# A change to a kernel

A Trainium2 kernel in raw Bass. Each change is traced through the code before it is run; then its result is given, and at the end why.

## The inputs

From the reference program:

~~~python
kernel_name = 'mk_macaron_d1_jaxref_r4_4f53df'
_drawn_inputs = setup_inputs
def setup_inputs(seed: int=0):
    np.random.seed(seed)
    _w = jnp.asarray
    def _L0_attn_setup():
        import jax, jax.numpy as jnp
        import numpy as np
        B, S, D, H, R = (8, 256, 256, 8, 32)
        DH = D // H
        def _lowrank(xh, U, V, b):
            t = jnp.einsum('bshd,hrd->bshr', xh, V)
            return jnp.einsum('bshr,hdr->bshd', t, U) + b
        key = jax.random.key(seed)
        ks = jax.random.split(key, 10)
        p = lambda k, shape: jax.random.normal(k, shape, dtype=jnp.float32) * 0.02
        return {'x': jax.random.normal(ks[0], (B, S, D), dtype=jnp.float32), 'Uq': p(ks[1], (H, DH, R)), 'Vq': p(ks[2], (H, R, DH)), 'bq': p(ks[3], (H, DH)), 'Uk': p(ks[4], (H, DH, R)), 'Vk': p(ks[5], (H, R, DH)), 'bk': p(ks[6], (H, DH)), 'Uv': p(ks[7], (H, DH, R)), 'Vv': p(ks[8], (H, R, DH)), 'bv': p(ks[9], (H, DH))}
    _L0_attn_in = _L0_attn_setup()
    def _L0_ffn_setup():
        import math
        import jax, jax.numpy as jnp
        import numpy as np
        B, T, D = (4, 1024, 256)
        H = 16
        HD = D // H
        CAP = int(1024 * 0.125)
        DFF = int(D * 4 * 2 / 3)
        EPS = 1e-06
        def rmsnorm(x, g):
            return x * jax.lax.rsqrt(jnp.mean(x * x, axis=-1, keepdims=True) + EPS) * g
        key = jax.random.key(seed)
        ks = jax.random.split(key, 9)
        s = lambda k, shape: jax.random.normal(k, shape, jnp.float32) * 0.02
        return {'x': jax.random.normal(ks[0], (B, T, D), jnp.float32), 'w_router': s(ks[1], (D,)), 'W_qkv': s(ks[2], (3 * D, D)), 'W_out': s(ks[3], (D, D)), 'g1': jnp.ones((D,), jnp.float32), 'g2': jnp.ones((D,), jnp.float32), 'W1': s(ks[4], (DFF, D)), 'W2': s(ks[5], (DFF, D)), 'W3': s(ks[6], (D, DFF))}
    _L0_ffn_in = _L0_ffn_setup()
    _d = {'L0_attn_x': _L0_attn_in['x'], 'L0_attn_Uq': _L0_attn_in['Uq'], 'L0_attn_Vq': _L0_attn_in['Vq'], 'L0_attn_bq': _L0_attn_in['bq'], 'L0_attn_Uk': _L0_attn_in['Uk'], 'L0_attn_Vk': _L0_attn_in['Vk'], 'L0_attn_bk': _L0_attn_in['bk'], 'L0_attn_Uv': _L0_attn_in['Uv'], 'L0_attn_Vv': _L0_attn_in['Vv'], 'L0_attn_bv': _L0_attn_in['bv'], 'L0_ffn_w_router': _L0_ffn_in['w_router'], 'L0_ffn_W_qkv': _L0_ffn_in['W_qkv'], 'L0_ffn_W_out': _L0_ffn_in['W_out'], 'L0_ffn_g1': _L0_ffn_in['g1'], 'L0_ffn_g2': _L0_ffn_in['g2'], 'L0_ffn_W1': _L0_ffn_in['W1'], 'L0_ffn_W2': _L0_ffn_in['W2'], 'L0_ffn_W3': _L0_ffn_in['W3']}
    _x0 = _d['L0_attn_x']
    _d['L0_attn_x'] = jax.random.normal(jax.random.fold_in(jax.random.key(seed), 1), (8, 2048, 256), dtype=_x0.dtype)
    del _x0
    return _d
def setup_inputs(seed=0):
    import zlib
    import numpy as np
    out = dict(_drawn_inputs(seed))
    spreads = {'L0_ffn_g1': (1.0, 0.6), 'L0_ffn_g2': (1.0, 0.6)}
    factors = {'L0_attn_Uq': 8.0,
     'L0_attn_Vq': 8.0,
     'L0_attn_bq': 8.0,
     'L0_attn_Uk': 8.0,
     'L0_attn_Vk': 8.0,
     'L0_attn_Uv': 8.0,
     'L0_attn_Vv': 8.0,
     'L0_attn_bv': 4.111,
     'L0_ffn_w_router': 8.0,
     'L0_ffn_W_qkv': 8.0,
     'L0_ffn_W_out': 8.0,
     'L0_ffn_W1': 8.0,
     'L0_ffn_W2': 8.0,
     'L0_ffn_W3': 8.0}
    for name, (base, spread) in spreads.items():
        noise = np.random.default_rng([zlib.crc32(name.encode()), seed]).standard_normal(out[name].shape)
        drawn = base * np.exp(spread * noise) if base else spread * noise
        out[name] = jnp.asarray(drawn.astype(out[name].dtype))
    for name, factor in factors.items():
        out[name] = (out[name] * factor).astype(out[name].dtype)
    return out
~~~

## The kernel

This version passes the check below. Parts that the changes do not touch are left out, as marked.

~~~python
from contextlib import ExitStack, contextmanager
import concourse.bass as bass
from concourse import mybir
P = 128
F32 = mybir.dt.float32
F32R = mybir.dt.float32r
U32 = mybir.dt.uint32
I32 = mybir.dt.int32
ALU = mybir.AluOpType
ACT = mybir.ActivationFunctionType
AX = mybir.AxisListType
B, S, D = 8, 2048, 256
T = S // P
H, DH = 8, 32
HG = P // DH
NG = H // HG
# ... lines 17 to 25 left out
    def __init__(self, engine, semaphore, base=0):
        self.engine, self.semaphore, self.base, self.n = engine, semaphore, base, 0
# ... lines 28 to 38 left out
def score_pass(nc, tag, x, add, w_router, y, scores):
# ... lines 40 to 43 left out
    ROWS = TG * P
    HALF = TG // 2
    OWN = 14
    with ExitStack() as ctx:
# ... lines 48 to 50 left out
        def sem(name):
            handle = nc.alloc_semaphore(f"{tag}_{name}")
            used.append(handle)
            return handle
        xb = sb("x", [P, NBUF, TG, D])
        ab = sb("add", [P, NBUF, TG, D]) if adding else None
# ... lines 57 to 64 left out
        ones = sb("ones", [P, P])
        ident = sb("ident", [P, P])
# ... lines 67 to 88 left out
        def _(sp):
            def load(b, half):
                k = b % NBUF
                rows = slice(b * ROWS + half * HALF * P, b * ROWS + (half + 1) * HALF * P)
                tiles = slice(half * HALF, (half + 1) * HALF)
                sp.dma_start(xb[:, k, tiles], x[rows, :].rearrange("(t p) d -> p t d", p=P)).then_inc(x_in[2 * k + half], 16)
# ... lines 95 to 107 left out
        def _(pool):
            nc.gpsimd.memset(ones[:], 1.0).then_inc(id_ready, 1)
# ... lines 110 to 122 left out
        def _(dve):
# ... lines 124 to 126 left out
            def affine_step(b, n):
# ... lines 128 to 147 left out
                elif n == 6:
                    dve.wait_ge(std_ready, b + 1)
                    nc.vector.reciprocal(v[7], v[6]).then_inc(dve_own, 1)
# ... lines 151 to 180 left out
            for b in range(GROUPS):
                k = b % NBUF
                for t in range(TG):
# ... lines 184 to 192 left out
                    nc.vector.tensor_tensor_reduce(out=junk[:, t % 4, :], in0=pw[:, 0:D], in1=xb[:, k, t, :],
                                                   scale=1.0, scalar=0.0, op0=ALU.mult, op1=ALU.add,
# ... lines 195 to 200 left out
        def _(act):
            act.wait_ge(w_in, 16)
            nc.scalar.copy(pw[:, 0:D], w[:]).then_inc(w_copied, 1)
            for b in range(GROUPS):
# ... lines 205 to 210 left out
                for half in range(2):
                    for t in range(half * HALF, half * HALF + HALF):
                        last = nc.scalar.activation(yb[:, k, t, :], xb[:, k, t, :], ACT.Identity,
                                                    scale=sm[:, k, 0, t:t + 1], bias=sm[:, k, 1, t:t + 1])
                    last.then_inc(y_half_done, 1)
                    act.wait_ge(y_half_done, 2 * b + half + 1)
                    rows = slice(b * ROWS + half * HALF * P, b * ROWS + (half + 1) * HALF * P)
# ... lines 218 to 220 left out
            nc.scalar.copy(sT[:], pt[:]).then_inc(sT_done, 1)
# ... lines 222 to 227 left out
        def _(pe):
            pe.wait_ge(id_ready, 2)
            pe.wait_ge(scores_done, GROUPS)
            nc.tensor.transpose(pt[:], sall[:].rearrange("p b t -> p (b t)"), ident[:]).then_inc(transposed, 1)
class FfnWeights:
    COUNT = 8 * 16
    def __init__(self, nc, tag, ctx, w_qkvT, w_outT, g1, g2, w1T, w2T, w3T):
        NC = D // P
# ... lines 236 to 238 left out
        self.tiles = (sb("wqkv", [P, NC, 3 * D]), sb("wout", [P, NC, D]), sb("w1", [P, NC, DFF]),
                      sb("w2", [P, NC, DFF]), sb("w3", [P, DFF_TILES, D]), sb("gain", [P, 2, NC]))
# ... lines 241 to 256 left out
class Factors:
# ... lines 258 to 262 left out
        self.tiles = (sb("facV", [P, 3, NG, P]), sb("facU", [P, 3, NG, P]), sb("bias", [P, 2, NG]), sb("vb", [P, D]))
# ... lines 264 to 271 left out
    def load(self, queue):
# ... lines 273 to 275 left out
        for n, (u, vt) in enumerate(lowrank):
            for h in range(H):
                r = (h % HG) * DH
                queue.dma_start(facV[r:r + DH, n, h // HG, r:r + DH], vt[h]).then_inc(self.loaded, 16)
                queue.dma_start(facU[r:r + DH, n, h // HG, r:r + DH], u[h]).then_inc(self.loaded, 16)
# ... lines 281 to 283 left out
def pick_tokens(nc, tag, scores, picked, weights):
    QUARTERS = 4
    Q = B * QUARTERS
    L = S // QUARTERS
    with ExitStack() as ctx:
# ... lines 289 to 291 left out
        def sem(name):
            handle = nc.alloc_semaphore(f"{tag}_{name}")
            used.append(handle)
            return handle
# ... lines 296 to 299 left out
        ones = sb("ones", [Q, Q])
        ident = sb("ident", [Q, Q])
# ... lines 302 to 310 left out
        before = sb("before", [P, 2, Q])
# ... lines 312 to 341 left out
        def _(pool):
            nc.gpsimd.memset(ones[:], 1.0).then_inc(consts, 1)
# ... lines 344 to 353 left out
        def _(dve):
            nc.vector.memset(before[:], 0.0).then_inc(zeroed, 1)
            own = Chain(dve, own_done)
            dve.wait_ge(loaded, 16)
            for r in range(CAP // 8):
                eight = slice(8 * r, 8 * r + 8)
                own.step(nc.vector.max(top[:, eight], sc[:]))
                if r == CAP // 8 - 1:
                    dve.sem_inc(tops_done, 1)
# ... lines 363 to 373 left out
            for b in range(B):
                first, end = b * QUARTERS, (b + 1) * QUARTERS
                for q in range(first, end):
                    for side, lists, op in ((0, (first, q), ALU.is_ge), (1, (q + 1, end), ALU.is_gt)):
# ... lines 378 to 381 left out
                        nc.vector.tensor_scalar(
                            junk[:, n % 4, 0:(lists[1] - lists[0]) * CAP],
                            all_top[:, lists[0]:lists[1], :].rearrange("p q c -> p (q c)"), topT[:, q:q + 1], None,
                            op, ALU.add, accum_out=before[:, side, q:q + 1]).then_inc(counted, 1)
# ... lines 386 to 398 left out
        def _(pe):
# ... lines 400 to 403 left out
            nc.tensor.transpose(pt[:, 1, :], indexf[:], ident[:]).then_inc(transposed, 1)
# ... lines 405 to 412 left out
def routed_ffn(nc, tag, x, add, picked, weights, y, factors=None):
    adding = add is not None
    NB = 4
    ROUNDS = B // NB
    NC = D // P
# ... lines 418 to 420 left out
    with ExitStack() as ctx:
# ... lines 422 to 424 left out
        def sem(name):
            handle = nc.alloc_semaphore(f"{tag}_{name}")
            used.append(handle)
            return handle
# ... lines 429 to 431 left out
        ones = sb("ones", [P, P])
        zeros = sb("zeros", [P, P])
        ident = sb("ident", [P, P])
# ... lines 435 to 453 left out
        oT = sb("oT", [P, NC, NB, P])
# ... lines 455 to 484 left out
        exp_done = sem("exp_done")
# ... lines 486 to 490 left out
        pv_done = sem("pv_done")
# ... lines 492 to 522 left out
        def _(pool):
            for i in range(ROUNDS):
                for b in range(i * NB, i * NB + NB):
                    rows = bass.IndirectOffsetOnAxis(ap=picked[:, b:b + 1], axis=0)
# ... lines 527 to 569 left out
        def _(dve):
# ... lines 571 to 611 left out
            for i in range(ROUNDS):
# ... lines 613 to 631 left out
                def normalize(s):
                    dve.wait_ge(exp_done, at(s))
                    nc.vector.reciprocal(rowsum[:, s], rowsum[:, s]).then_inc(recip_done, 1)
# ... lines 635 to 645 left out
                for s in range(NB):
                    o = ps[:, BANK_O + s % 2, :].rearrange("p (g two t) -> p two g t", g=NC, two=2)
                    dve.wait_ge(pv_done, at(s))
# ... lines 649 to 651 left out
                for s in range(NB):
# ... lines 653 to 656 left out
                    own.step(nc.vector.tensor_tensor_reduce(out=sq[:, s, :], in0=xr[:, s, :], in1=xr[:, s, :],
                                                            scale=1.0, scalar=0.0, op0=ALU.mult, op1=ALU.add,
# ... lines 659 to 684 left out
        def _(act):
# ... lines 686 to 700 left out
            for i in range(ROUNDS):
# ... lines 702 to 704 left out
                for g in range(NC):
                    nc.scalar.activation(hT[:, g].rearrange("p s t -> p (s t)"), ps[:, BANK_H + g, :], ACT.Copy,
                                         scale=gain[:, 0, g:g + 1]).then_inc(hT_done, 1)
# ... lines 708 to 710 left out
                for g in range(NC):
                    nc.scalar.copy(qT[:, g].rearrange("p s t -> p (s t)"), ps[:, BANK_Q + g, :]).then_inc(qT_copied, 1)
# ... lines 713 to 715 left out
                for s in range(NB):
# ... lines 717 to 720 left out
                    last.then_inc(exp_done, 1)
                for s in range(NB):
                    for half in range(2):
                        act.wait_ge(probs_turned, (i * NB + s) * 2 + half + 1)
                        if s >= 2 and half == 0:
                            act.wait_ge(pv_done, at(s - 2))
# ... lines 727 to 735 left out
                for g in range(NC):
                    nc.scalar.activation(hT[:, g].rearrange("p s t -> p (s t)"), ps[:, BANK_H2 + g, :], ACT.Copy,
                                         scale=gain[:, 1, g:g + 1]).then_inc(h2T_done, 1)
# ... lines 739 to 746 left out
        def _(pe):
            pe.wait_ge(weights_in, WEIGHTS)
            pe.wait_ge(consts, 6)
            for i in range(ROUNDS):
# ... lines 751 to 759 left out
                for which, bank in ((1, BANK_K), (0, BANK_Q)):
                    for g in range(NC):
                        for c in range(NC):
                            last = nc.tensor.matmul(ps[:, bank + g, :], wqkv[:, c, which * D + g * P:which * D + (g + 1) * P],
# ... lines 764 to 785 left out
                for s in range(NB):
                    pe.wait_ge(dve_probs_done, at(s))
                    pe.wait_ge(pool_probs_done, at(s))
                    for half in range(2):
                        if s > 0 or half > 0:
                            pe.wait_ge(probsT_copied, (i * NB + s) * 2 + half)
                        for j in range(GH):
                            last = nc.tensor.transpose(ps[:, BANK_PT + j // 4, (j % 4) * P:(j % 4 + 1) * P],
                                                       att[:, s, half * GH + j, :], ident[:])
# ... lines 795 to 806 left out
                    last.then_inc(pv_done, 1)
                for s in range(NB):
                    pe.wait_ge(oT_done, at(s))
                    for c in range(NC):
                        last = nc.tensor.matmul(ps[:, BANK_W + s, 0:D], oT[:, c, s, :],
                                                wout[:, c, :], start=(c == 0), stop=(c == NC - 1))
                    last.then_inc(proj_done, 1)
                for s in range(NB):
                    pe.wait_ge(h2_done, at(s))
                    for g in range(NC):
                        last = nc.tensor.transpose(ps[:, BANK_H2 + g, s * P:(s + 1) * P],
                                                   hn[:, at(s) - 1, g * P:(g + 1) * P], ident[:])
# ... lines 819 to 844 left out
def project(nc, tag, x, factors, qk, v_dram):
    with ExitStack() as ctx:
# ... lines 847 to 849 left out
        def sem(name):
            handle = nc.alloc_semaphore(f"{tag}_{name}")
            used.append(handle)
            return handle
# ... lines 854 to 856 left out
        facV, facU, bias, vb = factors.tiles
        w = sb("w", [P, 3, NG, P])
        ones = sb("ones", [P, P])
        ident = sb("ident", [P, P])
# ... lines 861 to 893 left out
        def _(pool):
            nc.gpsimd.memset(ones[:], 1.0).then_inc(consts, 1)
            pool.wait_ge(consts, 1)
            nc.gpsimd.affine_select(out=ident[:], in_=ones[:], compare_op=ALU.is_equal, fill=0.0, base=0,
# ... lines 898 to 924 left out
        def _(dve):
# ... lines 926 to 929 left out
            def statistics(k, loads, tiles):
                dve.wait_ge(x_in[k], loads * 16)
                for t in tiles:
                    nc.vector.bn_stats(stats[:, k, t, :], xb[:, k, t, :]).then_inc(stats_done, 1)
            def variances(b, k, first_batch=False):
# ... lines 935 to 937 left out
                if not first_batch:
# ... lines 939 to 946 left out
            def scales(b, k):
# ... lines 948 to 950 left out
                own.step(nc.vector.reciprocal(c[5], c[4]))
# ... lines 952 to 958 left out
            variances(0, 0, first_batch=True)
# ... lines 960 to 990 left out
        def _(act):
# ... lines 992 to 995 left out
            def normal(b, k, n):
                if n == 0:
                    act.wait_ge(affine_ready, b + 1)
                for t in range(n * TQ, (n + 1) * TQ):
                    nc.scalar.activation(xb[:, k, t, :], xb[:, k, t, :], ACT.Identity,
                                         scale=sm[:, k, 6, t:t + 1], bias=sm[:, k, 7, t:t + 1]).then_inc(xh_done, 1)
            roots(0, 0)
            normal(0, 0, 0)
            def pair(i, last_pair=False):
                for k in range(2):
                    b = i * 2 + k
                    for n in range(NQ):
                        at = b * NQ + n
                        act.wait_ge(turned, at + 1)
                        for g in range(NG):
                            nc.scalar.copy(xT[:, n % 2, g, :], pT[:, g, :]).then_inc(xT_copied, 1)
# ... lines 1012 to 1016 left out
                        elif k == 0 or not last_pair:
# ... lines 1018 to 1029 left out
        def _(pe):
# ... lines 1031 to 1039 left out
            def turn(b, k, n):
                for t in range(TQ):
                    if t == 0 or n == 0:
                        pe.wait_ge(xh_done, b * T + n * TQ + TQ)
                    for g in range(NG):
                        last = nc.tensor.transpose(pT[:, g, t * P:(t + 1) * P],
                                                   xb[:, k, n * TQ + t, g * P:(g + 1) * P], ident[:])
                last.then_inc(turned, 1)
            turn(0, 0, 0)
            def pair(i, last_pair=False):
                for k in range(2):
                    b = i * 2 + k
                    for n in range(NQ):
# ... lines 1053 to 1060 left out
                        elif k == 0 or not last_pair:
# ... lines 1062 to 1065 left out
                                last = nc.tensor.matmul(pv[:, t // 2, (t % 2) * D + g * P:(t % 2) * D + (g + 1) * P],
                                                        xT[:, n % 2, g, t * P:(t + 1) * P], w[:, 2, g, :],
                                                        start=True, stop=True)
                        last.then_inc(v_done, 1)
            with pe.Fori(0, B // 2 - 1) as i:
                pair(i)
# ... lines 1072 to 1103 stand in the diff
    NC = S // P
    QT = UQ // P
    TILES = NC * HG
    FOURS = TILES // HG
    BU = NG * NU
    HI_AT = (0, DH, 2 * DH, 3 * DH)
    SHIFT_AT = (3 * DH, 3 * DH, 3 * DH, 2 * DH)
    LAST_ROW = (3 * DH + 1, 3 * DH + 1, 3 * DH + 1, 4 * DH)
    HI_ROWS = ((0, 0, 1), (DH, 1, 2), (2 * DH, 2, 3), (3 * DH, 3, 4))
    Q_LO_ROWS = ((DH, 0, 1), (0, 1, 4))
    K_LO_ROWS = ((2 * DH, 0, 2), (DH, 2, 4))
# ... lines 1115 to 1128 stand in the diff
        return max(pool_chunks.index(c), 1)
    with ExitStack() as ctx:
        used = ctx.enter_context(cleared_semaphores(nc))
        def sb(name, shape, dt=F32):
            return ctx.enter_context(nc.sbuf_tensor(f"{tag}_{name}", shape, dt))
        def psum(name, shape):
            return ctx.enter_context(nc.psum_tensor(f"{tag}_{name}", shape, F32))
        def sem(name):
            handle = nc.alloc_semaphore(f"{tag}_{name}")
            used.append(handle)
            return handle
        qs = sb("qs", [P, NQB, HG, UQ], F32R)
        ks = sb("ks", [P, NG, HG, S], F32R)
        v = sb("v", [P, NG, NC, P])
        probs = sb("probs", [P, RING, HG, UQ])
        pool_sum = sb("pool_sum", [P, 2, HG, UQ])
        max_copy = sb("max_copy", [P, 2, 512])
        part_max = sb("part_max", [P, HG, QT, QT])
        neg_max = sb("neg_max", [P, HG * QT])
        max_row = sb("max_row", [HG * QT, P], F32R)
        ones = sb("ones", [P, P])
        ident = sb("ident", [P, P])
        oT = sb("oT", [P, UQ])
        zT = sb("zT", [P, UQ])
        rz = sb("rz", [P, QT, HG])
        o = sb("o", [P, 2, QT, HG, DH])
# ... lines 1155 to 1161 stand in the diff
        q_in = [sem(f"q_in{n}") for n in range(NQB)]
        k_in = [sem(f"k_in{n}") for n in range(NG)]
        v_in = [sem(f"v_in{n}") for n in range(NG)]
        load_turn = sem("load_turn")
        max_scores = sem("max_scores")
        max_copied = sem("max_copied")
        three_max_done = sem("three_max_done")
        part_max_done = sem("part_max_done")
        neg_max_done = sem("neg_max_done")
        max_turned = sem("max_turned")
        max_row_done = sem("max_row_done")
        max_in = sem("max_in")
        scores = sem("scores")
# ... lines 1175 to 1181 stand in the diff
        zT_done = sem("zT_done")
        z_turned = sem("z_turned")
        rz_done = sem("rz_done")
        o_turned = sem("o_turned")
        o_done = sem("o_done")
# ... lines 1187 to 1189 left out
        def _(sp):
            def load_q(b, un):
                g, u, k = un // NU, un % NU, (b * BU + un) % NQB
                src = qk[bass.ds(b, 1)].rearrange("a part g (h d) s -> part g d (a h) s", h=HG)
                cols = slice(u * UQ, (u + 1) * UQ)
                for to, first, end in HI_ROWS:
                    sp.dma_start(qs[to:to + DH, k, first:end].bitcast(F32), src[0, g, :, first:end, cols]
                                 ).then_inc(q_in[k], 16)
                for to, first, end in Q_LO_ROWS:
                    sp.dma_start(qs[to:to + DH, k, first:end].bitcast(F32), src[1, g, :, first:end, cols]
                                 ).then_inc(q_in[k], 16)
                for to, first, end in K_LO_ROWS:
                    sp.dma_start(qs[to:to + DH, k, first:end].bitcast(F32), src[0, g, :, first:end, cols]
                                 ).then_inc(q_in[k], 16)
            K_PIECES = [(part, *piece) for part, rows in ((0, HI_ROWS), (0, Q_LO_ROWS), (1, K_LO_ROWS)) for piece in rows]
            def load_k(b, g, pieces):
                src = qk[bass.ds(b, 1)].rearrange("a part g (h d) s -> part g d (a h) s", h=HG)
                for part, to, first, end in pieces:
                    sp.dma_start(ks[to:to + DH, g, first:end].bitcast(F32), src[part, NG + g, :, first:end]
                                 ).then_inc(k_in[g], 16)
            def load_v(b, g, half):
                first = half * NC // 2
                sp.dma_start(v[:, g, first:first + NC // 2],
                             v_dram[bass.ds(b * S + first * P, S // 2), g * P:(g + 1) * P]
# ... lines 1214 to 1218 left out
            def row_of_max(unit, un):
                sp.wait_ge(max_row_done, unit + 1)
                for first, end in ((0, HG - 1), (HG - 1, HG)):
                    to = SHIFT_AT[first]
                    sp.dma_start(qs[to:to + 1, unit % NQB, first:end].bitcast(F32)
                                 .rearrange("a h (t q) -> a (h t) q", q=P),
                                 max_row[first * QT:end * QT].bitcast(F32)).then_inc(max_in, 16)
            def store(unit, b, un):
                g, u = un // NU, un % NU
                sp.wait_ge(o_done, unit + 1)
                sp.sem_inc(load_turn, 1)
# ... lines 1230 to 1235 left out
            row_of_max(0, 0)
            def batch(b, first_batch=False, last=False):
                for un in range(BU):
                    unit = b * BU + un
                    if un + 2 < BU or not last:
                        sp.wait_ge(scores, unit * TILES)
                        sp.sem_inc(load_turn, 1)
                        load_q(b + (un + 2) // BU, (un + 2) % BU)
                    ahead = not first_batch if un < NU else not last
                    to_load = (b if un < NU else b + 1, 1 if un < NU else 0)
                    u = un % NU
                    if u == 0 and ahead:
                        sp.wait_ge(pv_done, unit * NC)
                        sp.sem_inc(load_turn, 1)
                    if u < NU - 1 and ahead:
                        load_k(*to_load, K_PIECES[3 * u:3 * u + 1])
                    elif ahead:
                        load_v(*to_load, 0)
                    if un > 0:
                        store(unit - 1, b, un - 1)
                    elif not first_batch:
                        store(unit - 1, b - 1, BU - 1)
                    if u < NU - 1 and ahead:
                        load_k(*to_load, K_PIECES[3 * u + 1:3 * u + 2])
                    elif ahead:
                        load_v(*to_load, 1)
                    if un + 1 < BU or not last:
                        row_of_max(unit + 1, un + 1)
                    if u < NU - 2 and ahead:
                        load_k(*to_load, K_PIECES[3 * u + 2:3 * u + 3])
                if last:
                    store(b * BU + BU - 1, b, BU - 1)
            batch(0, first_batch=True)
            for b in range(1, B - 1):
                batch(b)
            batch(B - 1, last=True)
            for k in range(2):
                sp.wait_ge(o_out[k], B * BU // 2 * 16)
        @block.gpsimd
        def _(pool):
            nc.gpsimd.memset(ones[:], 1.0).then_inc(consts, 1)
            pool.wait_ge(consts, 1)
            nc.gpsimd.affine_select(out=ident[:], in_=ones[:], compare_op=ALU.is_equal, fill=0.0, base=0,
                                    pattern=[[-1, P]], channel_multiplier=1).then_inc(consts, 1)
            pool.wait_ge(consts, 2)
            pool.wait_ge(zero_rows, 2)
# ... lines 1282 to 1321 stand in the diff
            nc.vector.memset(ks[odd_one, :, HG - 1].bitcast(F32), 0.0).then_inc(zero_rows, 1)
            nc.vector.memset(qs[odd_one, :, HG - 1].bitcast(F32), 0.0).then_inc(zero_rows, 1)
            def part_max_of(unit, n, first_unit=False):
                if n == 0 and not first_unit:
                    dve.wait_ge(neg_max_done, unit)
                t, c = divmod(n, QT)
# ... lines 1328 to 1331 left out
                if n == FOURS - 1:
                    dve.wait_ge(three_max_done, unit * FOURS + FOURS)
                    dve.wait_ge(part_max_done, unit * FOURS + FOURS)
                    if not first_unit:
                        dve.wait_ge(max_turned, unit)
                    nc.vector.tensor_reduce(neg_max[:], part_max[:].rearrange("p h t c -> p (h t) c"), AX.X, ALU.max,
# ... lines 1338 to 1344 stand in the diff
            for n in range(MAX_LEAD):
                part_max_of(1, n)
            def batch(b, first_batch=False, last=False):
                def normalize(prev, un_close):
                    k = (un_close - 1) % 2
                    dve.wait_ge(rz_done, prev + 1)
                    dve.wait_ge(o_turned, prev + 1)
# ... lines 1352 to 1358 stand in the diff
                    carry = un > 0 or not first_batch
                    for i in range(NCYC):
                        if carry and i == CLOSE_IN:
                            invert(unit - 1)
                        if carry and i == NORM_IN:
                            normalize(unit - 1, un)
                        ahead = un + 1 + (i + MAX_LEAD) // FOURS
                        if ahead < BU or not last:
                            part_max_of(unit + ahead - un, (i + MAX_LEAD) % FOURS)
                if last:
                    invert(b * BU + BU - 1)
                    normalize(b * BU + BU - 1, BU)
            batch(0, first_batch=True)
            for b in range(1, B - 1):
                batch(b)
            batch(B - 1, last=True)
        @block.scalar
        def _(act):
            def copy_max(unit, n, first_unit=False):
                act.wait_ge(max_scores, unit * FOURS + n + 1)
# ... lines 1379 to 1392 stand in the diff
                for un in range(BU):
                    unit = b * BU + un
                    carry = un > 0 or not first_batch
                    def free(c):
                        before, k = divmod(unit * NC + c - RING, NC)
# ... lines 1398 to 1408 stand in the diff
                            act.wait_ge(o_turned, n - 1)
                        nc.scalar.copy(oT[:], ps_acc[:]).then_inc(oT_done, 1)
                    def copy_z(n):
# ... lines 1412 to 1431 stand in the diff
                                copy_max(unit + ahead - un, (c + MAX_LEAD) % FOURS)
                if last:
                    copy_acc(b * BU + BU)
                    copy_z(b * BU + BU)
            batch(0, first_batch=True)
            for b in range(1, B - 1):
                batch(b)
            batch(B - 1, last=True)
        @block.tensor
        def _(pe):
            def scores_for_max(unit, un, n, first_unit=False):
                t, c = divmod(n, QT)
                if n >= 1 or not first_unit:
                    pe.wait_ge(three_max_done, unit * FOURS + n)
                    pe.wait_ge(max_copied, unit * FOURS + n)
                for h in range(HG):
                    rows = slice(HI_AT[h], HI_AT[h] + DH)
# ... lines 1449 to 1464 stand in the diff
            def batch(b, first_batch=False, last=False):
                for un in range(BU):
                    unit = b * BU + un
                    carry = un > 0 or not first_batch
                    turns = un + 1 < BU or not last
                    g, u = un // NU, un % NU
                    def pv(n, k, c):
                        if c == 0 and carry:
                            pe.wait_ge(oT_done, n)
                        for h in range(HG):
                            last = nc.tensor.matmul(ps_acc[h * DH:(h + 1) * DH, :],
                                                    v[:, k // NU, c, h * DH:(h + 1) * DH], probs[:, slot(n, c), h],
# ... lines 1477 to 1524 stand in the diff
                        n = (n + MAX_LEAD) % FOURS
                        if ahead >= BU and last:
                            return
                        if n == 0:
                            pe.wait_ge(q_in[(b * BU + ahead) % NQB], ((b * BU + ahead) // NQB + 1) * LOADS)
                            if ahead % NU == 0:
                                pe.wait_ge(k_in[ahead // NU % NG], (b + ahead // BU + 1) * LOADS)
                        scores_for_max(unit + ahead - un, ahead, n)
                    if u == 0:
                        pe.wait_ge(v_in[g], b * 32 + 32)
                    pe.wait_ge(max_in, unit * 32 + 32)
                    for i in range(NCYC):
                        j = i * PER_CYC
# ... lines 1538 to 1545 stand in the diff
                        elif carry:
                            pe.wait_ge(exp_done, unit * TILES)
                            pv(unit - 1, (un - 1) % BU, NC - 1)
                        if carry and i == CLOSE_IN:
                            close_z(unit - 1, (un - 1) % BU)
                        if carry and i == NORM_IN:
# ... lines 1552 to 1554 left out
                        if carry and i == CLOSE_IN:
                            turn_z(unit)
                        max_four(i)
                if last:
                    pe.wait_ge(exp_done, (b * BU + BU) * TILES)
                    pv(b * BU + BU - 1, BU - 1, NC - 1)
                    close_z(b * BU + BU - 1, BU - 1)
                    turn_z(b * BU + BU)
                    turn_o(b * BU + BU)
            batch(0, first_batch=True)
            for b in range(1, B - 1):
                batch(b)
            batch(B - 1, last=True)
def macaron_block(nc, x, qU, qVt, qb, kU, kVt, kb, vU, vVt, vb, w_router, w_qkvT, w_outT, g1, g2, w1T, w2T, w3T,
# ... lines 1569 to 1575 left out
    with nc.sbuf_tensor("picked", [P, B], U32) as picked:
# ... lines 1577 to 1590 left out
def kernel(L0_attn_x, L0_attn_Uq, L0_attn_Vq, L0_attn_bq, L0_attn_Uk, L0_attn_Vk, L0_attn_bk, L0_attn_Uv, L0_attn_Vv,
# ... lines 1592 to 1612 left out
    args = [nc.dram_tensor(f"in_{n}", a.shape, mybir.dt.from_np(a.dtype), kind="ExternalInput").ap()
            for n, a in arrays.items()]
    out = nc.dram_tensor("out", [B * S, D], F32, kind="ExternalOutput").ap()
    macaron_block(nc, *args, out)
    result = run_bass_kernel_spmd(nc, [{f"in_{n}": a for n, a in arrays.items()}], core_ids=[0])
    return result.results[0]["out"].reshape(B, S, D)
~~~

## The check

Each version is built for the chip and then run in the instruction-level simulator with its race detector on. The run must end, and the outputs must be finite and agree with the reference within bounds. A version can fail by a data race, a semaphore race, a deadlock, NaN or inf, wrong values, a read of memory that it has not written, or a refusal by the build. The simulator fills memory that was never written with NaN and refuses most reads of bytes that still belong to an earlier tile. The race detector takes semaphore waits and drains, with what follows from them, as order. Queue order serves between TensorE's matmuls and transposes, except in the row-tile case below; on another engine it does not order a compute instruction's write after an earlier compute instruction's read, whatever the distance. It also counts as data races, when nothing orders them, two engines on one PSUM bank and 32-partition quadrant, reads included; two matmuls from different row tiles of one tiling mode into one bank and quadrant; and two Pool instructions in which different Q7 cores both read or both write the same 16 partitions, the cores being counted from each operand's start partition. A wait on an engine's compute instruction covers its earlier compute instructions. Most reads of SBUF or PSUM bytes last written under another tensor's name are refused, padding included.

## Change 1, to the kernel above

~~~diff
--- before.py
+++ after.py
@@ -1072,32 +1072,32 @@
             pair(B // 2 - 1, last_pair=True)
 NCYC = 16
 MAX_LEAD = 4
-RAW_CHUNKS = (14, 15)
-DMA_PAIRS = ((2, 3), (4, 5), (6, 7), (8, 9), (10, 11), (12, 13))
-DMA_BEFORE_ADD = (1, 1, 2, 3, 4, 5)
-POOL_CHUNKS = (0, 1, 2, 4, 6, 8, 10, 12)
-CLOSE_IN = 5
-NORM_IN = 6
+DMA_PAIRS = ((2, 3), (4, 5), (6, 7), (8, 9), (10, 11), (12, 13), (14, 15))
+POOL_CHUNKS = (0, 1, 2, 4, 6, 8, 10, 12, 14)
+CLOSE_IN = 6
+NORM_IN = 7
 TURN_MAX_IN = 13
 RINGS = 3
-def score_banks(tiles, per_cyc):
-    users = [w for j in range(tiles) for w in ((j, "m") if j == TURN_MAX_IN * per_cyc + 1 else (j,))]
-    order, last, laps = [0, 2, 1], {}, []
-    for lap in range(3):
-        bank, after = {}, {}
-        for w in users:
-            if w == CLOSE_IN * per_cyc + 2:
-                after["z"] = last.get(RINGS - 1)
-                last[RINGS - 1] = ("z", lap)
-                order.remove(RINGS - 1)
-            if w == (NORM_IN + 1) * per_cyc + 2:
-                order.insert(0, RINGS - 1)
-            k = order.pop(0)
-            order.append(k)
-            bank[w], after[w], last[k] = k, last.get(k), (w, lap)
-        laps.append((bank, {w: (x[0], lap - x[1]) for w, x in after.items() if x}))
-    assert laps[1] == laps[2] and laps[0][0] == laps[1][0]
-    return laps[1]
+def score_banks(units, tiles, per_cyc):
+    order, last, bank, after = list(range(RINGS)), {}, {}, {}
+    def use(user, k):
+        bank[user], after[user], last[k] = k, last.get(k), user
+    def take(user):
+        k = order.pop(0)
+        order.append(k)
+        use(user, k)
+    take((-1, "m"))
+    for unit in range(units):
+        for j in range(tiles):
+            if unit > 0 and j == CLOSE_IN * per_cyc + 2:
+                use((unit, "z"), order.pop(0))
+            if unit > 0 and j == (NORM_IN + 1) * per_cyc + 2:
+                order.insert(0, bank[unit, "z"])
+            take((unit, j))
+            if unit + 1 < units and j == TURN_MAX_IN * per_cyc + 1:
+                take((unit, "m"))
+    use((units, "z"), order[0])
+    return bank, after
 def attend(nc, tag, qk, v_dram, out):
     UQ = 512
     NU = S // UQ
@@ -1115,14 +1115,15 @@
     LOADS = 8 * 16
     RING = 9
     NQB = 3
+    MERGES_OUT = 4
     PER_CYC = TILES // NCYC
     SCALE = float(DH) ** -0.5
     dma_sources = [c for _, c in DMA_PAIRS]
     pool_chunks = list(POOL_CHUNKS)
-    assert sorted(pool_chunks + dma_sources + list(RAW_CHUNKS)) == list(range(NC))
+    assert sorted(pool_chunks + dma_sources) == list(range(NC))
     ADDS = len(pool_chunks) - 1
     ND = len(DMA_PAIRS)
-    BANK, AFTER = score_banks(TILES, PER_CYC)
+    BANK, AFTER = score_banks(B * BU, TILES, PER_CYC)
     def slot(unit, c):
         return (unit * NC + c) % RING
     def adds_through(c):
@@ -1155,7 +1156,8 @@
         ps_max = psum("ps_max", [P, HG, 512])
         ps_s = psum("ps_s", [P, RINGS, UQ])
         ps_acc = psum("ps_acc", [P, UQ])
-        ps_close = ps_s[:, RINGS - 1]
+        def ps_close(unit):
+            return ps_s[:, BANK[unit + 1, "z"]]
         consts = sem("consts")
         ones_row = sem("ones_row")
         zero_rows = sem("zero_rows")
@@ -1175,7 +1177,7 @@
         exp_done = sem("exp_done")
         pv_done = sem("pv_done")
         pool_added = sem("pool_added")
-        dma_added = [sem(f"dma_added{n}") for n in range(2)]
+        dma_added = [sem(f"dma_added{n}") for n in range(MERGES_OUT)]
         dma_turn = sem("dma_turn")
         z_done = sem("z_done")
         oT_done = sem("oT_done")
@@ -1282,40 +1284,43 @@
             for first, end in ((0, HG - 1), (HG - 1, HG)):
                 to = SHIFT_AT[first]
                 nc.gpsimd.memset(ks[to:to + 1, :, first:end].bitcast(F32), 1.0).then_inc(ones_row, 1)
-            def batch(b, first_batch=False):
-                for un in range(BU):
-                    unit = b * BU + un
-                    acc = pool_sum[:, un % 2]
-                    def start_pair(d):
-                        a, c = DMA_PAIRS[d]
-                        pool.wait_ge(pv_done, unit * NC + a + 1)
-                        pool.wait_ge(exp_done, unit * TILES + c * HG + HG)
-                        pool.sem_inc(dma_turn, 1)
-                        nc.gpsimd.dma_start(probs[:, slot(unit, a)], probs[:, slot(unit, c)], accum_op=ALU.add
-                                            ).then_inc(dma_added[(un * ND + d) % 2], 16)
-                    for n in range(ADDS):
-                        for d in range(ND):
-                            if DMA_BEFORE_ADD[d] == n:
-                                start_pair(d)
-                        c = pool_chunks[n + 1]
-                        paired = [d for d in range(ND) if DMA_PAIRS[d][0] == c]
-                        if paired:
-                            k = un * ND + paired[0]
-                            pool.wait_ge(dma_added[k % 2], (b * (BU * ND // 2) + k // 2 + 1) * 16)
-                        else:
-                            pool.wait_ge(exp_done, unit * TILES + c * HG + HG)
-                        if n == 0:
-                            if un > 1 or not first_batch:
-                                pool.wait_ge(z_done, unit - 1)
-                            a = probs[:, slot(unit, pool_chunks[0])]
-                        else:
-                            pool.wait_ge(pool_added, unit * ADDS + n)
-                            a = acc
-                        nc.gpsimd.tensor_tensor(acc, a, probs[:, slot(unit, c)], ALU.add).then_inc(pool_added, 1)
-            batch(0, first_batch=True)
-            for b in range(1, B - 1):
-                batch(b)
-            batch(B - 1)
+            def start_pair(unit, d):
+                a, c = DMA_PAIRS[d]
+                pool.wait_ge(pv_done, unit * NC + a + 1)
+                pool.wait_ge(exp_done, unit * TILES + c * HG + HG)
+                pool.sem_inc(dma_turn, 1)
+                nc.gpsimd.dma_start(probs[:, slot(unit, a)], probs[:, slot(unit, c)], accum_op=ALU.add
+                                    ).then_inc(dma_added[(unit * ND + d) % MERGES_OUT], 16)
+            def add(unit, n):
+                acc = pool_sum[:, unit % 2]
+                c = pool_chunks[n + 1]
+                paired = [d for d in range(ND) if DMA_PAIRS[d][0] == c]
+                if paired:
+                    k = unit * ND + paired[0]
+                    pool.wait_ge(dma_added[k % MERGES_OUT], (k // MERGES_OUT + 1) * 16)
+                else:
+                    pool.wait_ge(exp_done, unit * TILES + c * HG + HG)
+                if n == 0:
+                    if unit > 1:
+                        pool.wait_ge(z_done, unit - 1)
+                    first = probs[:, slot(unit, pool_chunks[0])]
+                else:
+                    pool.wait_ge(pool_added, unit * ADDS + n)
+                    first = acc
+                nc.gpsimd.tensor_tensor(acc, first, probs[:, slot(unit, c)], ALU.add).then_inc(pool_added, 1)
+            for unit in range(B * BU):
+                if unit > 0:
+                    add(unit - 1, ADDS - 2)
+                start_pair(unit, 0)
+                if unit > 0:
+                    add(unit - 1, ADDS - 1)
+                start_pair(unit, 1)
+                for d in range(2, ND):
+                    add(unit, d - 2)
+                    start_pair(unit, d)
+                add(unit, ND - 2)
+            for n in (ADDS - 2, ADDS - 1):
+                add(B * BU - 1, n)
         @block.vector
         def _(dve):
             odd_one = slice(SHIFT_AT[HG - 1], SHIFT_AT[HG - 1] + DH)
@@ -1338,7 +1343,7 @@
                                             negate=True).then_inc(neg_max_done, 1)
             def invert(unit):
                 dve.wait_ge(z_turned, unit + 1)
-                nc.vector.reciprocal(rz[:], ps_close.rearrange("p (t h d) -> p t h d", t=QT, h=HG)[:, :, :, 0]
+                nc.vector.reciprocal(rz[:], ps_close(unit).rearrange("p (t h d) -> p t h d", t=QT, h=HG)[:, :, :, 0]
                                      ).then_inc(rz_done, 1)
             for n in range(FOURS):
                 part_max_of(0, n, first_unit=True)
@@ -1352,7 +1357,7 @@
                     if un_close > 2 or not first_batch:
                         dve.wait_ge(o_out[k], (b * (BU // 2) + (un_close - 1) // 2) * 16)
                     nc.vector.tensor_tensor(
-                        o[:, k], ps_close.rearrange("p (t h d) -> p t h d", t=QT, h=HG),
+                        o[:, k], ps_close(prev).rearrange("p (t h d) -> p t h d", t=QT, h=HG),
                         rz[:].unsqueeze(3).to_broadcast([P, QT, HG, DH]), ALU.mult).then_inc(o_done, 1)
                 for un in range(BU):
                     unit = b * BU + un
@@ -1379,14 +1384,14 @@
                 if n >= 2 or not first_unit:
                     act.wait_ge(part_max_done, unit * FOURS + n - 1)
                 nc.scalar.copy(max_copy[:, n % 2], ps_max[:, HG - 1]).then_inc(max_copied, 1)
-            def row_of_max(unit, bank, first_unit=False):
+            def row_of_max(unit, first_unit=False):
                 act.wait_ge(max_turned, unit + 1)
                 if not first_unit:
                     act.wait_ge(max_in, unit * 32)
-                nc.scalar.copy(max_row[:], ps_s[0:HG * QT, bank, 0:P]).then_inc(max_row_done, 1)
+                nc.scalar.copy(max_row[:], ps_s[0:HG * QT, BANK[unit - 1, "m"], 0:P]).then_inc(max_row_done, 1)
             for n in range(FOURS):
                 copy_max(0, n, first_unit=True)
-            row_of_max(0, BANK["m"], first_unit=True)
+            row_of_max(0, first_unit=True)
             for n in range(MAX_LEAD):
                 copy_max(1, n)
             def batch(b, first_batch=False, last=False):
@@ -1398,11 +1403,9 @@
                         act.wait_ge(pv_done, before * NC + k + 1)
                         if k in pool_chunks:
                             act.wait_ge(pool_added, before * ADDS + adds_through(k))
-                        if k in RAW_CHUNKS:
-                            act.wait_ge(z_done, before + 1)
                         if k in dma_sources:
                             d = before * ND + dma_sources.index(k)
-                            act.wait_ge(dma_added[d % 2], (d // 2 + 1) * 16)
+                            act.wait_ge(dma_added[d % MERGES_OUT], (d // MERGES_OUT + 1) * 16)
                     def copy_acc(n):
                         act.wait_ge(pv_done, n * NC)
                         if un > 1 or not first_batch:
@@ -1412,20 +1415,20 @@
                         act.wait_ge(z_done, n)
                         if un > 1 or not first_batch:
                             act.wait_ge(z_turned, n - 1)
-                        nc.scalar.copy(zT[:], ps_close).then_inc(zT_done, 1)
+                        nc.scalar.copy(zT[:], ps_close(n - 1)).then_inc(zT_done, 1)
                     for j in range(TILES):
                         c, h = divmod(j, HG)
                         if h == 0 and (carry or c >= RING):
                             free(c)
                         act.wait_ge(scores, unit * TILES + j + 1)
-                        nc.scalar.activation(probs[:, slot(unit, c), h], ps_s[:, BANK[j]], ACT.Exp, scale=SCALE
+                        nc.scalar.activation(probs[:, slot(unit, c), h], ps_s[:, BANK[unit, j]], ACT.Exp, scale=SCALE
                                              ).then_inc(exp_done, 1)
                         if carry and j == 1:
                             copy_acc(unit)
                         if carry and j == CLOSE_IN * PER_CYC + 1:
                             copy_z(unit)
                         if j == TURN_MAX_IN * PER_CYC + 1 and (un + 1 < BU or not last):
-                            row_of_max(unit + 1, BANK["m"])
+                            row_of_max(unit + 1)
                         if h == HG - 1:
                             ahead = un + 1 + (c + MAX_LEAD) // FOURS
                             if ahead < BU or not last:
@@ -1449,16 +1452,26 @@
                     last = nc.tensor.matmul(ps_max[:, h], qs[rows, unit % NQB, h, t * P:(t + 1) * P],
                                             ks[rows, un % BU // NU, h, c * 512:(c + 1) * 512], start=True, stop=True)
                 last.then_inc(max_scores, 1)
-            def turn_max(unit, bank):
+            def after_last(unit, w):
+                if AFTER[unit, w] is None:
+                    return
+                before, x = AFTER[unit, w]
+                if x == "z":
+                    pe.wait_ge(o_done, before)
+                elif x == "m":
+                    pe.wait_ge(max_row_done, before + 2)
+                else:
+                    pe.wait_ge(exp_done, before * TILES + x + 1)
+            def turn_max(unit):
                 pe.wait_ge(neg_max_done, unit + 1)
-                nc.tensor.transpose(ps_s[0:HG * QT, bank, 0:P], neg_max[:], ident[:]).then_inc(max_turned, 1)
+                nc.tensor.transpose(ps_s[0:HG * QT, BANK[unit - 1, "m"], 0:P], neg_max[:], ident[:]).then_inc(max_turned, 1)
             pe.wait_ge(consts, 2)
             pe.wait_ge(q_in[0], LOADS)
             pe.wait_ge(k_in[0], LOADS)
             for n in range(FOURS):
                 scores_for_max(0, 0, n, first_unit=True)
             pe.wait_ge(q_in[1], LOADS)
-            turn_max(0, BANK["m"])
+            turn_max(0)
             for n in range(MAX_LEAD):
                 scores_for_max(1, 1, n)
             pe.wait_ge(ones_row, 2)
@@ -1477,48 +1490,28 @@
                                                     start=(c == 0), stop=(c == NC - 1))
                         last.then_inc(pv_done, 1)
                     def close_z(n, k):
-                        if k == (un - 1) % BU:
-                            after_last("z")
-                        for c in RAW_CHUNKS:
-                            for h in range(HG):
-                                nc.tensor.matmul(ps_close[h * DH:(h + 1) * DH, :], ones[:, 0:DH], probs[:, slot(n, c), h],
-                                                 start=(c == RAW_CHUNKS[0]), stop=False)
+                        after_last(n + 1, "z")
                         pe.wait_ge(pool_added, n * ADDS + ADDS)
                         for h in range(HG):
-                            last = nc.tensor.matmul(ps_close[h * DH:(h + 1) * DH, :], ones[:, 0:DH],
-                                                    pool_sum[:, k % 2, h], start=False, stop=True)
+                            last = nc.tensor.matmul(ps_close(n)[h * DH:(h + 1) * DH, :], ones[:, 0:DH],
+                                                    pool_sum[:, k % 2, h], start=True, stop=True)
                         last.then_inc(z_done, 1)
                     def turn_z(n):
                         pe.wait_ge(zT_done, n)
                         for t in range(QT):
-                            last = nc.tensor.transpose(ps_close[:, t * P:(t + 1) * P], zT[:, t * P:(t + 1) * P], ident[:])
+                            last = nc.tensor.transpose(ps_close(n - 1)[:, t * P:(t + 1) * P], zT[:, t * P:(t + 1) * P], ident[:])
                         last.then_inc(z_turned, 1)
                     def turn_o(n):
                         pe.wait_ge(rz_done, n)
                         pe.wait_ge(oT_done, n)
                         for t in range(QT):
-                            last = nc.tensor.transpose(ps_close[:, t * P:(t + 1) * P], oT[:, t * P:(t + 1) * P], ident[:])
+                            last = nc.tensor.transpose(ps_close(n - 1)[:, t * P:(t + 1) * P], oT[:, t * P:(t + 1) * P], ident[:])
                         last.then_inc(o_turned, 1)
-                    def after_last(w):
-                        x, before = AFTER[w]
-                        if x == "m" and before == 0 and not turns:
-                            x, before = AFTER["m"]
-                        if x == "z" and not carry:
-                            x, before = AFTER["z"]
-                        if before and not carry:
-                            if BANK[w] == BANK["m"]:
-                                pe.wait_ge(max_row_done, 1)
-                        elif x == "z":
-                            pe.wait_ge(o_done, unit)
-                        elif x == "m":
-                            pe.wait_ge(max_row_done, unit + 2 - before)
-                        else:
-                            pe.wait_ge(exp_done, (unit - before) * TILES + x + 1)
                     def score(j):
                         c, h = divmod(j, HG)
                         rows = slice(0, LAST_ROW[h])
-                        after_last(j)
-                        nc.tensor.matmul(ps_s[:, BANK[j]], ks[rows, g, h, c * P:(c + 1) * P], qs[rows, unit % NQB, h, :],
+                        after_last(unit, j)
+                        nc.tensor.matmul(ps_s[:, BANK[unit, j]], ks[rows, g, h, c * P:(c + 1) * P], qs[rows, unit % NQB, h, :],
                                          start=True, stop=True).then_inc(scores, 1)
                     def max_four(n):
                         ahead = un + 1 + (n + MAX_LEAD) // FOURS
@@ -1538,8 +1531,8 @@
                         score(j)
                         score(j + 1)
                         if i == TURN_MAX_IN and turns:
-                            after_last("m")
-                            turn_max(unit + 1, BANK["m"])
+                            after_last(unit, "m")
+                            turn_max(unit + 1)
                         if i > 0:
                             pe.wait_ge(exp_done, unit * TILES + j)
                             pv(unit, un, i - 1)
~~~

### Trace

1. Hunks in order.
 - Constants: `RAW_CHUNKS` and `DMA_BEFORE_ADD` go, a seventh pair (14, 15) comes, `POOL_CHUNKS` has nine entries, `CLOSE_IN`/`NORM_IN` become 6/7.
 - `score_banks` is computed over all units of `ps_s`.
 - `MERGES_OUT = 4`; the assertion and call change.
 - `ps_close` becomes a function of the unit.
 - `dma_added` has four semaphores.
 - Pool loop: new order over `probs` and `pool_sum`.
 - DVE: `invert` and `normalize` read the bank through `ps_close(...)`.
 - ACT: `row_of_max`, `free`, `copy_z` and the exp source change.
 - PE: `after_last`, `turn_max`, `close_z`, `turn_z`, `turn_o`, `score` change.

2. Sizes: NC=16, TILES=64, PER_CYC=4, BU=8, 64 units, ND=7, ADDS=8. Pool chunks 0,1,2,4,...,14 plus sources 3,5,...,15 make 16 entries, so the assertion holds. The sum covers 0, 1 and seven merged pairs, hence all 16 chunks. The removed raw matmuls in `close_z` are therefore replaced, and `start=True, stop=True` suits one matmul per 32-partition quadrant. The Trainium skill's PSUM page gives the zero region as the bank times the written quadrants, so h=1 does not clear h=0.

3. Does the bank plan match issue order? `take((-1,"m"))` gives bank 0, order [1,2,0]. Unit 0: j=0 bank 1 (AFTER None, return), j=1 bank 2 (None), j=2 bank 0 after (-1,"m"), waiting `max_row_done` 1, which `row_of_max(0)` supplies. After j=53 the plan takes (0,"m"); PE at i=13 issues `score(52)`, `score(53)`, `turn_max(1)`. Its bank was last used by j=51: wait exp_done 52. j=54 follows 52, 55 follows 53, 56 follows (0,"m"): `max_row_done` ≥ 2, incremented by `row_of_max(1)` after exp 53. No circle there.

4. Unit ≥1, z: the plan pops z before j=26. PE runs `close_z` in i=6 ahead of the tiles with index j+2; the placing of those calls lies in left-out lines 1552 to 1554, around the `NORM_IN` branch. z follows j=23: exp_done ≥ unit*64+24. Scores 26 to 33 alternate over two banks, each waiting for the tile two before. The bank returns at j=34, in i=8, with AFTER (unit,"z"), so `pe.wait_ge(o_done, unit)`; `normalize(unit-1)` makes the unit-th increment. Keys are plain integers since the batches are Python loops.

5. Is the z bank ever touched by two engines? `close_z` waits exp 23; ACT then reads the other two banks. `copy_z` waits z_done; `turn_z` waits zT_done; `invert` waits z_turned; `turn_o` waits rz_done; `normalize` waits o_turned; score 34 waits o_done. All name BANK[unit,"z"]: `ps_close(unit-1)`, `ps_close(n-1)` with n=unit, and `ps_close(prev)` with prev=unit-1. Every pair of users is ordered.

6. Last unit 63: `turns` is false and the plan takes no m. `use((64,"z"), order[0])` names a bank last used by an exp tile of unit 63; PE has already waited exp_done 4096. `ps_close(63)` finds key (64,"z"). No missing key.

7. Do the closing instructions still fit? `copy_z` follows exp 25, whose scores are issued at the start of i=6, before `close_z`. DVE inverts at i=6 before its part-max, PE does `max_four(6)` after `turn_z`. At i=7 `turn_o` precedes `max_four(7)`, DVE normalizes before part-max 7. At i=8 score 34 needs only that normalize. SP's `store(unit-1)` waits for it, then `row_of_max(unit+1)` needs i=13. No cycle. `rz` is overwritten by the next `invert`, which waits z_turned; PE had passed the o_done wait of score 34 one unit earlier, so the old read is ordered too.

8. Pool order in a steady unit u: add(u-1,6), pair 0, add(u-1,7), pair 1, add 0, pair 2, add 1, pair 3, add 2, pair 4, add 3, pair 5, add 4, pair 6, add 5. add n uses chunk `pool_chunks[n+1]`: n=0 chunk 1 unpaired, n≥1 pair n-1. add 5 wants pair 4, issued; add 6 wants pair 5, add 7 pair 6, both issued in u.

9. Can two merges share a semaphore in flight? k=7u+d, sharing k and k+4. Pair 4 is issued after add 2, which waited pair 1, and pair 0 was waited in add 1. Pair 5 comes after pair 2 was waited, pair 6 after pair 3. Next unit: k=7 shares with 3, waited in add 4; k=8 with pair 4, waited in add 5; k=9 with pair 5, waited in add 6; k=10 with pair 6, waited in add 7. The DMA page of the Trainium skill warns that two DMAs on one semaphore fill each other's count; here the former is always complete. Target (k//4+1)*16: k=447 is the 112th on semaphore 3, wait 1792. Correct, and the last of every semaphore is awaited by an add, so no increment outlives the block. ACT's wait uses the same formula; later increments depend on the earlier full count.

10. Does the merge race with readers? `start_pair` waits pv_done through a and exp_done through c, so PE is done with slot a and the source is written. PE reading c beside the DMA is a read against a read. Pool reads a only after `dma_added`. Pair 6 waits pv_done u*16+15, which is pv(14) at i=15, and exp_done u*64+64.

11. Ring reuse, nine slots. `free(c)` for k = c-9 mod 16:
 - k=0,1: pool_added 1, covering add 0, which reads both.
 - k=14: index 8, all adds of the unit, so pair 6 has also completed.
 - k=15: source index 6, its DMA is awaited.
 The removed `z_done` wait served PE's raw reads of 14 and 15, which are gone; pv reads are still covered by `pv_done`.

12. Deadlock between ACT and Pool: exp of chunk 9 wants add 0, after pair 1 (pv 4, exp 5). Chunk 11 wants add 1, after pair 2 (pv 6, exp 7). Chunk 13 wants add 2, after pair 3 (pv 8, exp 9). Chunk 15 wants add 3, after pair 4 (pv 10, exp 11). Next unit: chunk 1 wants add 4 after pair 5 (exp 13); chunk 3 wants add 5 after pair 6 (exp 15, pv 14 at i=15); chunk 5 wants add 6, nothing new; chunk 7 wants add 7 after pair 0' (pv' 2, exp' 3). `close_z` at i=6 wants add 7, and pv' 2 is issued at i=3. Every requirement lies earlier.

13. `pool_sum`: add(u,0) writes buffer u%2 after z_done ≥ u-1, meaning `close_z(u-2)` read it. Later adds wait pool_added u*8+n. `close_z` takes `k % 2` with k=(un - 1) % BU, and BU is even, so the parities agree. Both start on partition 0, so each Q7 core keeps its own 16. Tail: adds 6 and 7 of unit 63 bring pool_added to 512, which the last `close_z` needs.

14. `dma_turn` is incremented seven times per unit; no printed line waits on it. Two semaphores more; SBUF and PSUM sizes are unchanged.

15. Nothing was found to fail. The riskiest new access is the merge of (14, 15), running across the unit boundary, closed by `act.wait_ge(dma_added[d % MERGES_OUT], ...)` and pool_added in `free`; next is the z bank, closed by `pe.wait_ge(o_done, before)`. The forecast is a pass, with residual doubt for the left-out lines.

Verdict before the run: it passes the check (chance of passing: 88 in 100).

### Result

The version passed the check. It also gave the right result on a Trainium2 chip.

## Why change 1 passed

A near version failed with a semaphore race:

~~~text
SemaphoreRace: Pool (I-5907) waits for semaphore $123 at_dma_added0 >= 16, which can be met by Pool (I-5895) (incremented it to 16) and also by Pool (I-5905) (incremented it to 32): on hardware the wait may pass after either.
~~~

From that version to this one:

~~~diff
--- before.py
+++ after.py
@@ -1116,4 +1116,5 @@
     RING = 9
     NQB = 3
+    MERGES_OUT = 4
     PER_CYC = TILES // NCYC
     SCALE = float(DH) ** -0.5
@@ -1177,5 +1178,5 @@
         pv_done = sem("pv_done")
         pool_added = sem("pool_added")
-        dma_added = [sem(f"dma_added{n}") for n in range(2)]
+        dma_added = [sem(f"dma_added{n}") for n in range(MERGES_OUT)]
         dma_turn = sem("dma_turn")
         z_done = sem("z_done")
@@ -1290,5 +1291,5 @@
                 pool.sem_inc(dma_turn, 1)
                 nc.gpsimd.dma_start(probs[:, slot(unit, a)], probs[:, slot(unit, c)], accum_op=ALU.add
-                                    ).then_inc(dma_added[(unit * ND + d) % 2], 16)
+                                    ).then_inc(dma_added[(unit * ND + d) % MERGES_OUT], 16)
             def add(unit, n):
                 acc = pool_sum[:, unit % 2]
@@ -1297,5 +1298,5 @@
                 if paired:
                     k = unit * ND + paired[0]
-                    pool.wait_ge(dma_added[k % 2], (k // 2 + 1) * 16)
+                    pool.wait_ge(dma_added[k % MERGES_OUT], (k // MERGES_OUT + 1) * 16)
                 else:
                     pool.wait_ge(exp_done, unit * TILES + c * HG + HG)
@@ -1405,5 +1406,5 @@
                         if k in dma_sources:
                             d = before * ND + dma_sources.index(k)
-                            act.wait_ge(dma_added[d % 2], (d // 2 + 1) * 16)
+                            act.wait_ge(dma_added[d % MERGES_OUT], (d // MERGES_OUT + 1) * 16)
                     def copy_acc(n):
                         act.wait_ge(pv_done, n * NC)
~~~

The easiest place to break was the count on `dma_added`, because the rewritten Pool loop lets merges run further ahead of the adds that wait for them. In unit 0 the order is pair 0, pair 1, add 0, pair 2, add 1, and add 1 is the first wait for pair 0.

With two semaphores, pairs 0 and 2 share `dma_added0`. Pair 2 is already issued when the wait for 16 is reached, and its increment leads to 32. That matches the message: `at_dma_added0 >= 16` can be met by the increment to 16 and by the one to 32. The message gives instruction ids rather than pair numbers, but the counts identify them: the first two increments of `dma_added0` in the code are those of pairs 0 and 2, and the only Pool wait on it for 16 is the one in add 1.

With `MERGES_OUT = 4`, merge k shares only with k+4, and the add that waits for k always comes before merge k+4. Pair 4 follows add 2, after pair 0 was awaited in add 1. Across the unit boundary, merge 7 follows add 4, which awaited merge 3, and merge 10 follows add 7, which awaited merge 6. The targets `(k // MERGES_OUT + 1) * 16` on Pool and the same formula on ACT follow the new split.

The deciding rule is the message's. The Trainium skill's DMA page gives the matching hazard: two DMAs in flight on one semaphore can fill each other's count.

The trace in hindsight. The forecast was right. Step 9 decided it: it listed k and k+4 and found the wait for k ahead of merge k+4, inside a unit and over the boundary. Its last target also recounts: 447 // 4 + 1 = 112, times 16 is 1792. Step 7's placing of `turn_o` before `max_four(7)`, and step 4's placing of the j+2 tiles, rested on left-out lines. The pass settles the doubt about those lines for the checker, and the chip run gave the right result as well.

To carry over. When a reordering lets asynchronous DMAs run further ahead, list for each semaphore the next DMA that increments it beyond the count that a wait names, and check that its increment is ordered after that wait or after the increments it counts, across loop boundaries too.
